# A change to a kernel

A Trainium2 kernel in raw Bass. Each change is traced through the code before it is run; then its result is given, and at the end why.

## The inputs

From the reference program:

~~~python
kernel_name = 'mk_recurrent_d2_jaxref_r8_963ed3'
~~~

The reference program's inputs, by name, type and shape:

~~~text
L0_attn_x: float32 [4, 1024, 128]
L0_attn_qkv_w: float32 [3072, 128]
L0_attn_out_w: float32 [128, 1024]
L0_attn_bias_p: float32 [16, 1, 1]
L0_attn_bias_a: float32 [16, 1, 1]
L0_attn_rope_freqs: float32 [32]
L0_ffn_attn_nw: float32 [128]
L0_ffn_attn_nb: float32 [128]
L0_ffn_wg: float32 [128, 8]
L0_ffn_inter_w: float32 [8, 128, 512]
L0_ffn_inter_b: float32 [8, 512]
L0_ffn_output_w: float32 [8, 512, 128]
L0_ffn_output_b: float32 [8, 128]
L0_ffn_res_inter_w: float32 [128, 512]
L0_ffn_res_inter_b: float32 [512]
L0_ffn_res_output_w: float32 [512, 128]
L0_ffn_res_output_b: float32 [128]
L0_ffn_res_coef: float32 [128, 2]
L1_attn_q_w: float32 [128, 128]
L1_attn_k_w: float32 [128, 128]
L1_attn_v_w: float32 [128, 128]
L1_attn_o_w: float32 [128, 128]
L1_attn_cs_w1: float32 [32, 128]
L1_attn_cs_b1: float32 [32]
L1_attn_cs_w2: float32 [16, 32]
L1_attn_cs_b2: float32 [16]
L1_attn_decay_params: float32 [16, 8]
L1_ffn_gate_W: float32 [8, 128]
L1_ffn_gate_b: float32 [8]
L1_ffn_wi_W: float32 [512, 128]
L1_ffn_wi_b: float32 [512]
L1_ffn_wo_W: float32 [128, 512]
L1_ffn_wo_b: float32 [128]
L1_ffn_lora_A: float32 [8, 4, 128]
L1_ffn_lora_B: float32 [8, 512, 4]
~~~

## The kernel

This version passes the check below. Parts that the changes do not touch are left out, as marked.

~~~python
from contextlib import ExitStack
import math
import concourse.bass as bass
from concourse import mybir
ALU = mybir.AluOpType
ACT = mybir.ActivationFunctionType
AX_X = mybir.AxisListType.X
F32 = mybir.dt.float32
BF16 = mybir.dt.bfloat16
I32 = mybir.dt.int32
U32 = mybir.dt.uint32
P = 128
B, S, D = 4, 1024, 128
NT = B * S // P
BT = S // P
H, DH = 16, 64
# ... lines 17 to 19 left out
CAP = B * S // E
SCALE = 1.0 / math.sqrt(DH)
ER = E * R
NZ = E + ER
NV = BT
RING = 4
DMA = 16
CH = 512
# ... lines 28 to 31 left out
TAB = 2 * S - P
FLEN = 2 * S
# ... lines 34 to 46 left out
def row_stats(v, ch, src, st, b, eps, sem_var):
# ... lines 48 to 53 left out
    n = slice(b * BT, b * BT + BT)
# ... lines 55 to 66 left out
def prepare(nc, K, io, sb, ps, sem):
# ... lines 68 to 91 left out
    hT = [sb(f"res_hidden_t{i}", [P, FT, CH]) for i in range(2)]
# ... lines 93 to 95 left out
    tp = [ps(f"prep_t{i}", [P, 2 * CH]) for i in range(2)]
    logit_bank, counts = ps("logit_ps", [P, CH]), ps("count_ps", [P, 2, NT, E])
    lps = logit_bank[:, 0:NT * (E + 2)].rearrange("p (t e) -> p t e", e=E + 2)
    pre, tot = counts[:, 0], counts[:, 1]
    op = [ps(f"res_out_ps{i}", [P, CH // P, D]) for i in range(2)]
    CT = CH // P
    NR = NT // CT
    X, XN, A, AT = K.XN, K.XN, K.SACC, sb("a_t", [P, B * S])
    vt = [sb(f"v_parts_a{i}", [P, H, 2, DH], BF16) for i in range(2)]
    v32 = [hT[0][:, c, :].rearrange("p (h d) -> p h d", d=DH) for c in range(2)]
# ... lines 106 to 108 left out
    vw = [(K.COS, K.SIN)[i // 2][:, i % 2, :].bitcast(BF16).rearrange("p (h a d) -> p h a d", a=2, d=DH) for i in range(4)]
    vb_ready, vb_hi, vb_lo, vb_wr = sem("vb_ready"), sem("vb_hi"), sem("vb_lo"), [sem(f"vb_wr{s}") for s in range(4)]
    vb_ps = [logit_bank[:].rearrange("p (h d) -> p h d", d=DH),
             counts[:].rearrange("p a t e -> p (a t e)").rearrange("p (h d) -> p h d", d=DH)]
    def v_tiles(n):
        return range(n - 1, n) if n >= 1 else range(0)
    def v_ps(c):
        return op[c][:].rearrange("p t d -> p (t d)").rearrange("p (h d) -> p h d", d=DH)
    def v_heads(c):
        return slice(c * H // 2, c * H // 2 + H // 2)
# ... lines 119 to 122 left out
    def hidden_ps(i):
        return tp[i // 2][:, i % 2 * CH:i % 2 * CH + CH]
# ... lines 125 to 130 left out
    with nc.Block() as block:
# ... lines 132 to 200 left out
        def _(v):
            ch = Chain(v, dve_own)
            def stats(b):
                n = slice(b * BT, b * BT + BT)
# ... lines 205 to 217 left out
            def affine(b):
                n = slice(b * BT, b * BT + BT)
# ... lines 220 to 279 left out
        def _(pe):
            def v_rows(t):
                pe.wait_ge(K.wv_in, DMA)
                pe.wait_ge(tr_out, turned_by("xn", t // BT))
                for c in range(2):
                    if t >= 1:
                        pe.wait_ge(va_taken, 2 * t + c - 1)
                    pe.matmul(op[c][:].rearrange("p t d -> p (t d)"), K.XNT[:, t * P:t * P + P],
                              K.wv[:, c * CH:c * CH + CH], start=True, stop=True).then_inc(va_ready, 1)
            pe.wait_ge(ident_ready, 1)
            def logits(b):
                pe.wait_ge(tr_out, turned_by("a", b))
                for t in range(b * BT, b * BT + BT):
                    mm = pe.matmul(lps[:, t, :], AT[:, t * P:t * P + P], wgc[:], start=True, stop=True)
                if b == B - 1:
                    mm.then_inc(logit_ready, 1)
            for n, (kind, b) in enumerate(turns):
# ... lines 297 to 300 left out
                for t in range(BT):
                    mm = pe.transpose(tp[n % 2][:, t * P:t * P + P], src[:, b * BT + t, :], K.ident[:])
                mm.then_inc(tr_ready, 1)
# ... lines 304 to 313 left out
            def hidden(j, i):
                if j >= 1:
                    pe.wait_ge(h_out, FT * (j - 1) + i + 1)
                pe.matmul(hidden_ps(i), w1r[:, i * P:i * P + P], AT[:, j * CH:j * CH + CH],
                          start=True, stop=True).then_inc(h_ready, 1)
            def out(j, i):
# ... lines 320 to 322 left out
                elif i == 0:
                    pe.wait_ge(va_taken, 2 * NV)
                pe.wait_ge(h_out, FT * j + i + 1)
                for c in range(CT):
                    mm = pe.matmul(op[s][:, c, :], hT[s][:, i, c * P:c * P + P], w2r[:, i, :],
                                   start=(i == 0 and c == 0), stop=(i == FT - 1), skip_group_check=True)
                if i == FT - 1:
                    mm.then_inc(o_ready, 1)
            def late(t):
                if t is None:
                    return
                for c in range(2):
                    if t >= 1:
                        pe.wait_ge(vb_lo, 2 * t + c - 1)
                    elif c == 0:
                        pe.wait_ge(idx_ready, 1)
                    pe.matmul(vb_ps[c].rearrange("p h d -> p (h d)"), K.XNT[:, (NV + t) * P:(NV + t + 1) * P],
                              K.wv[:, c * CH:c * CH + CH], start=True, stop=True).then_inc(vb_ready, 1)
# ... lines 341 to 364 left out
        def _(act):
# ... lines 366 to 383 left out
            for n, (kind, b) in enumerate(turns):
                dst = K.XNT if kind == "xn" else AT
                act.wait_ge(tr_ready, n + 1)
                rows = dst[:, b * S:b * S + S]
                act.copy(rows if kind == "a" else rows[:, ::-1], tp[n % 2][:]).then_inc(tr_out, 1)
# ... lines 389 to 419 left out
            for j in range(NR):
# ... lines 421 to 429 left out
                elif j < NR - 1:
# ... lines 431 to 448 left out
def experts(nc, K, io, sb, ps, sem):
# ... lines 450 to 453 left out
    pos, ang, tn = sb("pos", [P, S]), sb("ang", [P, S]), sb("turns", [P, S])
# ... lines 455 to 468 left out
    hp = [ps(f"hid_ps{i}", [P, CH]) for i in range(4)]
    op = [ps(f"out_ps{i}", [P, CAP // P, D]) for i in range(2)]
    tp = [ps(f"dt_ps{i}", [P, CH]) for i in range(2)]
# ... lines 472 to 474 left out
    with nc.Block() as block:
        @block.sync
        def _(sp):
# ... lines 478 to 480 left out
            for i in range(P // (DH // 2)):
# ... lines 482 to 497 left out
        def _(g):
            g.iota(pos[:], pattern=[[1, S]], base=0, channel_multiplier=0,
                   allow_small_or_imprecise_dtypes=True).then_inc(pos_made, 1)
            g.iota(dist[:], pattern=[[1, FLEN]], base=-(S - 1), channel_multiplier=0,
# ... lines 502 to 505 left out
            for h in range(2):
                g.wait_ge(pos_made, 5 + h)
                g.memset(sign[h * DH:h * DH + DH // 2, :], -1.0).then_inc(pos_made, 1)
        @block.tensor
        def _(pe):
            def turn(e):
# ... lines 512 to 514 left out
                for c in range(CT):
                    mm = pe.transpose(tp[e % 2][:, c * P:c * P + P], dx[e % RING][:, c, :], K.ident[:])
                mm.then_inc(dt_ready, 1)
# ... lines 518 to 525 left out
            def out(e):
# ... lines 527 to 529 left out
                for i in range(FT):
                    pe.wait_ge(h_out, FT * e + i + 1)
                    for c in range(CT):
                        mm = pe.matmul(op[s][:, c, :], hT[s][:, i, c * P:c * P + P], w2[e % RING][:, i, :],
                                       start=(i == 0 and c == 0), stop=(i == FT - 1), skip_group_check=True)
                mm.then_inc(o_ready, 1)
# ... lines 536 to 562 left out
        def _(v):
# ... lines 564 to 569 left out
            def residual(b):
                n = slice(b * BT, b * BT + BT)
# ... lines 572 to 601 left out
            for e in range(E):
# ... lines 603 to 607 left out
                elif e == B:
# ... lines 609 to 616 left out
def project(nc, K, io, sb, ps, sem):
    qk_ready, pair, turned = sem("qk_ready"), sem("pair"), sem("rope_turned")
# ... lines 619 to 622 left out
    t1 = [sb(f"rope_cos{i}", [P, 2, CH]) for i in range(2)]
    rq = [sb(f"rotated{i}", [P, 2, CH]) for i in range(4)]
    parts = [sb(f"qk_parts{i}", [P, 4, CH], BF16) for i in range(4)]
    pp = [ps(f"proj_ps{i}", [P, 4, CH]) for i in range(2)]
    NC = S // CH
    XNT = K.XNT
# ... lines 629 to 642 left out
    def rope(v, gi, j):
        c, s, r = j % NC, j % 2, j % 4
        cs = slice(c * CH, c * CH + CH)
        q4 = pp[s][:].rearrange("p (k w) c -> p k w c", w=2)
        v.wait_ge(qk_ready, gi * NJ + (j + 1))
        v.tensor_tensor(q4[:, :, 1, :], q4[:, :, 1, :], SIN[:, :, cs], ALU.mult).then_inc(turned, 1)
        v.tensor_tensor(t1[s][:], q4[:, :, 0, :], COS[:, :, cs], ALU.mult).then_inc(turned, 1)
        v.wait_ge(lo_ready, gi * NJ + max(j, 1))
        v.wait_ge(turned, gi * (2 * NJ) + 2 * (j + 1))
        v.tensor_tensor(rq[r][:], q4[:, :, 1, :], t1[s][:], ALU.add).then_inc(pair, 1)
    def hi_part(act, gi, j):
        s = j % 4
        act.wait_ge(pair, gi * NJ + (j + 3))
# ... lines 656 to 661 left out
    def write(act, gi, j):
        b, c, s = j // NC, j % NC, j % 4
        act.wait_ge(lo_ready, gi * NJ + (j + 2 + LEAD))
        act.dma_start(K.qkscr[bass.ds(gi + b * G, 1), :, :, c * CH:c * CH + CH].rearrange("o p k c -> (o p) k c"),
                      parts[s][:]).then_inc(qk_wr[s], DMA)
    with nc.Block() as block:
        @block.sync
        def _(sp):
            with sp.Fori(0, G // 2 - 1) as gh:
                for r in range(2):
                    sp.wait_ge(qk_ready, gh * (2 * NJ) + (r + 1) * NJ)
                    sp.dma_start(wqk[r][:], io["wqk"][bass.ds(gh * 2 + (r + 2), 1)].rearrange("o p k m -> (o p) k m")).then_inc(wqk_in[r], DMA)
            for s in range(4):
                sp.wait_ge(qk_wr[s], DMA * NJ // 4 + 1)
            for s in range(2):
                load_scores_in(sp, K, 0, s)
                for k in range(4):
                    load_table(sp, K, 0, s, k)
        @block.gpsimd
        def _(g):
            def gather(t):
                g.indirect_dma_start(out=K.MOE[:, t, :], out_offset=None, in_=K.eout,
                                     in_offset=bass.IndirectOffsetOnAxis(K.gather_idx[:, t:t + 1], 0),
                                     bounds_check=E * CAP - 1, oob_is_err=False).then_inc(gath, DMA)
            def mix(b):
                n = slice(b * BT, b * BT + BT)
                g.tensor_tensor(K.MOE[:, n, :], K.MOE[:, n, :], last_axis(K.coef_moe[:, n], D), ALU.mult).then_inc(mixed, 1)
            def mix_in(b):
                n = slice(b * BT, b * BT + BT)
                g.wait_ge(mixed, b + 1)
                g.tensor_tensor(K.G0[:, n, :], K.G0[:, n, :], K.MOE[:, n, :], ALU.add).then_inc(mix_ready, 1)
            for gi in range(G):
                for j, b, c in jobs():
                    lo_part(g, gi, j)
                    n = gi * NJ + j
                    if n == 0:
                        for s in range(2):
                            g.wait_ge(K.e_wr[s], DMA * E // 2)
                    if n < 3 * NT // 2:
                        if n % 3 < 2:
                            gather(n // 3 * 2 + n % 3)
                    elif n % 2 == 0:
                        k = (n - 3 * NT // 2) // 2
                        if k == 0:
                            g.wait_ge(gath, DMA * NT)
                        (mix, mix_in)[k % 2](k // 2)
        @block.vector
        def _(v):
            for _ in range(2):
                v.nop().then_inc(pair, 1)
            v.nop().then_inc(lo_ready, LEAD + 1)
            with v.Fori(0, G) as gi:
                for j, b, c in jobs():
                    rope(v, gi, j)
        @block.scalar
        def _(act):
            for s in range(4):
                act.nop().then_inc(qk_wr[s], 1)
            def step(gi, u, there):
                if there(u + LEAD):
                    hi_part(act, gi, u + LEAD)
                if there(u):
                    write(act, gi, u)
            run_jobs(act, step)
            act.wait_ge(mix_ready, B)
            act.activation(K.G0[:], K.G0[:], ACT.Silu).then_inc(g0_ready, 1)
            for s in range(4):
                act.wait_ge(qk_wr[s], G * (DMA * NJ // 4) + 1)
        @block.tensor
        def _(pe):
            with pe.Fori(0, G // 2) as gh:
                for r in range(2):
                    pe.wait_ge(wqk_in[r], gh * DMA + DMA)
                    for j, b, c in jobs():
                        s = j % 2
                        pe.wait_ge(pair, gh * (2 * NJ) + (r * NJ + j + 1))
                        x, lo = XNT[:, b * S:b * S + S], c * CH
                        for i in range(4):
                            rows = x[:, S - lo - CH:S - lo][:, ::-1] if i < 2 else x[:, lo:lo + CH]
                            mm = pe.matmul(pp[s][:, i, :], wqk[r][:, i, :], rows, start=True, stop=True)
                        mm.then_inc(qk_ready, 1)
def load_scores_in(sp, K, ix, s):
    q = K.qkscr[bass.ds(ix % B * G + ix // B, 1)].rearrange("o p k c -> (o p) k c")
    rows = slice(s * DH, s * DH + DH)
    sp.dma_start(K.QS[s][0:DH, :], q[rows, 0, :]).then_inc(K.qk_in[s], DMA)
# ... lines 747 to 754 stand in the diff
    sp.dma_start(K.TB[s][:, k * n:k * n + n], tab).then_inc(K.tab_in[s], DMA)
def attend(nc, K, io, sb, ps, sem):
    qk_in, tab_in = K.qk_in, K.tab_in
    v_in, wo_in = [sem(f"av_in{s}") for s in range(2)], sem("aw_in")
    s_ready, biased, exped = sem("s_ready"), sem("biased"), sem("exped")
    turned, hi_act, hi_dve = sem("turned"), sem("hi_by_act"), sem("hi_by_dve")
    low_made, lo_in = sem("low_made"), [sem(f"lo_in{i}") for i in range(4)]
# ... lines 762 to 768 stand in the diff
    NP, NL = 4, 4
    PR = [sb(f"probs{i}", [P, S]) for i in range(NP)]
    LQ = [sb(f"probs_lo{i}", [P, S], BF16) for i in range(NL)]
    ident16 = sb("ident_bf16", [P, P], BF16)
    PT = sb("probs_t_hi", [P, 2 * BT, BT, P], BF16)
    LO = sb("probs_t_lo", [P, 2 * BT, BT, P], BF16)
    WB = sb("wo_parts", [P, 2, H, P], BF16)
    OH = [sb(f"out_t_hi{i}", [P, CH], BF16) for i in range(2)]
    OL = [sb(f"out_t_lo{i}", [P, CH], BF16) for i in range(2)]
    SH = sb("share", [P, 4, D])
    ot_hi, wo_ready = [sem(f"ot_hi{c}") for c in range(2)], sem("wo_ready")
    neg_max, row_sum = sb("neg_max", [P, 16]), sb("row_sum", [P, 16])
    inv = sb("inv_sum", [P, 16])
    gate = sb("wait_holder", [P, 2])
    sp_ = [ps(f"score_ps{i}", [P, S]) for i in range(2)]
    tp = [ps(f"turn_ps{i}", [P, BT, P], BF16) for i in range(2)]
    ov = [ps(f"pv_ps{i}", [P, 4, P]) for i in range(2)]
    PRB = [PR[i][:].bitcast(BF16)[:, 1::2] for i in range(NP)]
    def by_dve(n):
        return n % 2 == 1
    def copied(eng, it, n):
        if by_dve(n):
            eng.wait_ge(hi_dve, at(it, BT, (n + 1) // 2))
        else:
            eng.wait_ge(hi_act, at(it, BT, n // 2 + 1))
# ... lines 794 to 800 stand in the diff
            step(0, u, lambda x: 0 <= x < U)
        with eng.Fori(0, NI - 1) as it:
            for u in range(U):
                step(it, u, lambda x: True)
        for u in range(U):
            step(NI - 1, u, lambda x: x < U)
# ... lines 807 to 813 stand in the diff
                row = H * 2 * DH
                v = bass.AP(tensor=K.vscr.tensor, offset=(ix % B) * (BT * P * row) + ((ix // B) * 2 + s) * (2 * DH),
                            ap=[[row, P], [P * row, BT], [1, 2 * DH]])
                sp.dma_start(VV[s][:], v).then_inc(v_in[s], DMA)
            def lo_turn(it, n):
                r = n % U
                sp.wait_ge(low_made, at(it, U, n + 1))
                if n % BT == 0 and not (isinstance(it, int) and it == 0):
                    sp.wait_ge(pv_ready, at(it, 2, n // BT - 1))
                sp.sem_inc(add_begun, 1)
                sp.dma_start(LO[:, r, :, :], LQ[n % NL][:], transpose=True).then_inc(lo_in[n % NL], DMA)
            def units(g, b, last=False):
                it = g * B + b
                for n in range(U):
                    lo_turn(it, n)
                    s = n // BT
                    if n % BT == 2 and not (isinstance(it, int) and it == 0):
                        sp.wait_ge(op_ready, at(it, 4, 2 * (s + 1) - 4))
                        load_v(it, s)
                    if n in LOADS and not (last and b == B - 1):
                        s = LOADS.index(n)
                        sp.wait_ge(s_ready, at(it, U, BT * (s + 1)))
                        sp.wait_ge(biased, at(it, U, BT * (s + 1)))
                        load_scores_in(sp, K, it + 1, s)
                    if LOADS[0] < n <= LOADS[0] + 4 and b == B - 1 and not last:
                        load_table(sp, K, g + 1, 0, n - LOADS[0] - 1)
                    k = n + U - LOADS[1] - 1
                    if k < 4 and b == 0 and not (isinstance(it, int) and it == 0):
                        load_table(sp, K, g, 1, k)
            for s in range(2):
                load_v(0, s)
            sp.dma_start(WO[:], io["wo2"].rearrange("h p m -> p h m")).then_inc(wo_in, DMA)
            for b in range(B):
                units(0, b)
            with sp.Fori(1, G - 1) as g:
                for b in range(B):
                    units(g, b)
            for b in range(B):
# ... lines 852 to 869 stand in the diff
                    copied(pe, it, n - 2)
                for k in range(BT):
                    mm = pe.transpose(tp[n % 2][:, k, :], PRB[n % NP][:, k * P:k * P + P], ident16[:])
                mm.then_inc(turned, 1)
            def by_v(it, hh, j):
                h = hh % 2
                if j == 0:
                    pe.wait_ge(v_in[h], at(it, DMA, DMA * (hh // 2 + 1)))
                    copied(pe, it, BT * hh + BT - 2)
                    copied(pe, it, BT * hh + BT - 1)
                if j == HI_STEPS:
                    for i in range(NL):
                        pe.wait_ge(lo_in[i], at(it, DMA * U // NL, DMA * BT // NL * (hh + 1)))
                i = j // 2
                if j == 0 or j == 2:
                    pe.wait_ge(scaled, at(it, 4, 2 * hh + i + 1))
                for k in range(j % 2 * 4, j % 2 * 4 + 4):
                    if j < HI_STEPS:
                        r = BT * h + 4 * i
                        mm = pe.matmul(ov[i][:], VV[h][:, k, :], PT[:, r:r + 4, k, :], start=(k == 0),
                                       stop=False, skip_group_check=True)
                    else:
                        for c in range(2):
                            r = BT * h + 4 * c
                            mm = pe.matmul(ov[c][c * DH:c * DH + DH], VV[h][:, k, 0:DH], LO[:, r:r + 4, k, :],
                                           start=False, stop=(k == BT - 1), skip_group_check=True)
                if j == V_STEPS - 1:
                    mm.then_inc(pv_ready, 1)
            def out(it, hh):
                w = it // B * 2 + hh % 2
                pe.wait_ge(wo_ready, 2)
                w_hi, w_lo = [WB[:, i, bass.ds(w, 1), :].rearrange("p o m -> p (o m)") for i in range(2)]
                for c in range(2):
                    pe.wait_ge(ot_ready[c], at(it, 2, hh + 1))
                    for k in range(4):
                        q = slice(k * P, k * P + P)
                        pe.matmul(ov[c][:, k, :], OH[c][:, q], w_hi, start=(k == 0), stop=False, skip_group_check=True)
                        pe.matmul(ov[c][:, k, :], OH[c][:, q], w_lo, start=False, stop=False, skip_group_check=True)
                        mm = pe.matmul(ov[c][:, k, :], OL[c][:, q], w_hi, start=False, stop=True, skip_group_check=True)
# ... lines 909 to 918 stand in the diff
                    by_v(it, n // BT, n % BT)
            pe.wait_ge(zeroed, 2)
            run(pe, step)
        @block.vector
        def _(v):
            def bias_max(it, n):
                s, t = n // BT % 2, n % BT
                v.wait_ge(s_ready, at(it, U, n + 1))
                if t == 0:
                    v.wait_ge(tab_in[s], (it + n // U) // B * (4 * DMA) + 4 * DMA)
                if not (isinstance(it, int) and it == 0 and n < 2):
                    v.wait_ge(exped, at(it, U, n - 1))
                j = t * P
                v.memset(gate[:, n % 2:n % 2 + 1], 0.0)
                v.tensor_tensor_reduce(SB[n % 2][:], sp_[n % 2][:], TB[s][:, j:j + S], -1.0, 3.0e38,
                                       ALU.add, ALU.min, neg_max[:, n % 16:n % 16 + 1]).then_inc(biased, 1)
            def invert(it, hh):
                h = hh % 2
                v.wait_ge(exped, at(it, U, BT * (hh + 1)))
                v.wait_ge(scaled, at(it, 4, 2 * hh + 2))
                v.reciprocal(inv[:, BT * h:BT * h + BT], row_sum[:, BT * h:BT * h + BT]).then_inc(recip, 1)
            def split_wo():
                v.wait_ge(wo_in, DMA)
                v.tensor_copy(WB[:, 0, :, :], WO[:]).then_inc(wo_ready, 1)
                v.wait_ge(wo_ready, 1)
                v.tensor_tensor(WB[:, 1, :, :], WO[:], WB[:, 0, :, :], ALU.subtract).then_inc(wo_ready, 1)
            def untile(it, n):
                if n % BT == 1 and not (isinstance(it, int) and it == 0 and n < U):
                    v.wait_ge(pv_ready, at(it, 2, n // BT - 1))
                v.wait_ge(turned, at(it, U, n + 1))
                v.tensor_copy(PT[:, n % U, :, :], tp[n % 2][:]).then_inc(hi_dve, 1)
            def take_out(it, hh):
                v.wait_ge(pv_ready, at(it, 2, hh + 1))
                v.tensor_copy(OH[1][:], ov[1][:].rearrange("p t q -> p (t q)")).then_inc(ot_hi[1], 1)
                for c in range(2):
                    v.wait_ge(ot_hi[c], at(it, 2, hh + 1))
                    v.tensor_tensor(OL[c][:], ov[c][:].rearrange("p t q -> p (t q)"), OH[c][:],
                                    ALU.subtract).then_inc(ot_ready[c], 1)
            def scale_share(it, hh):
                h = hh % 2
                v.wait_ge(recip, at(it, 2, hh + 1))
                v.wait_ge(op_ready, at(it, 4, 2 * hh + 1))
                v.wait_ge(added, at(it, 2, hh + 1))
                v.tensor_tensor(SH[:], ov[0][:], last_axis(inv[:, BT * h:BT * h + 4], D), ALU.mult).then_inc(scaled, 1)
                v.wait_ge(op_ready, at(it, 4, 2 * hh + 2))
                v.wait_ge(scaled, at(it, 4, 2 * hh + 2))
                for k in range(4):
                    row = (it % B) * BT + 4 + k
                    acc = K.SACC[:, row, :] if isinstance(row, int) else K.SACC[:, bass.ds(row, 1), :].rearrange("p o d -> p (o d)")
                    ins = v.scalar_tensor_tensor(out=acc, in0=ov[1][:, k, :], scalar=inv[:, BT * h + 4 + k:BT * h + 5 + k],
                                                 in1=acc, op0=ALU.mult, op1=ALU.add)
                ins.then_inc(scaled, 1)
            def step(it, u, there):
                n = u + LV
                hh, j = n // BT, n % BT
                if isinstance(it, int) and it == 0 and u == 4 - LS:
                    split_wo()
                if there(n) and j == OUT_STEP:
# ... lines 977 to 983 stand in the diff
                if there(u + LT) and by_dve(u + LT):
                    untile(it, u + LT)
            v.memset(K.SACC[:], 0.0).then_inc(zeroed, 1)
            v.tensor_copy(ident16[:], K.ident[:]).then_inc(zeroed, 1)
            v.nop().then_inc(scaled, 2)
            run(v, step)
        @block.scalar
        def _(act):
            def exp(it, n):
                act.wait_ge(biased, at(it, U, n + 1))
                if not (isinstance(it, int) and it == 0 and n < NP):
                    act.wait_ge(turned, at(it, U, n - NP + 1))
                    act.wait_ge(low_made, at(it, U, n - NP + 1))
                m = n % 16
                if n % BT == 0 and not (isinstance(it, int) and it == 0 and n < U):
                    act.wait_ge(recip, at(it, 2, n // BT - 1))
                act.activation(PR[n % NP][:], SB[n % 2][:], ACT.Exp, bias=neg_max[:, m:m + 1], scale=-1.0,
                               accum_out=row_sum[:, m:m + 1]).then_inc(exped, 1)
            def untile(it, n):
                if n % BT == 0 and not (isinstance(it, int) and it == 0 and n < U):
                    act.wait_ge(pv_ready, at(it, 2, n // BT - 1))
                act.wait_ge(turned, at(it, U, n + 1))
                act.copy(PT[:, n % U, :, :], tp[n % 2][:]).then_inc(hi_act, 1)
            def take_out(it, hh):
                act.wait_ge(pv_ready, at(it, 2, hh + 1))
                act.copy(OH[0][:], ov[0][:].rearrange("p t q -> p (t q)")).then_inc(ot_hi[0], 1)
            def step(it, u, there):
                n = u + LV
                if there(n) and n % BT == OUT_STEP:
                    take_out(it, n // BT)
                if there(u + LE):
                    exp(it, u + LE)
                if there(u + LT) and not by_dve(u + LT):
                    untile(it, u + LT)
            run(act, step)
        @block.gpsimd
        def _(g):
            def low(it, n):
                g.wait_ge(exped, at(it, U, n + 1))
                if not (isinstance(it, int) and it == 0 and n < NL):
                    g.wait_ge(lo_in[n % NL], at(it, DMA * U // NL, DMA * (n // NL)))
                g.tensor_tensor(LQ[n % NL][:], PR[n % NP][:], PRB[n % NP], ALU.subtract).then_inc(low_made, 1)
            def add_share(it, h):
                g.wait_ge(scaled, at(it, 4, 2 * h + 3))
                g.sem_inc(add_begun, 1)
                row = (it % B) * BT
                acc = K.SACC[:, row:row + 4, :] if isinstance(row, int) else K.SACC[:, bass.ds(row, 4), :]
                g.tensor_tensor(acc, acc, SH[:], ALU.add).then_inc(added, 1)
            def step(it, u, there):
                if there(u + LT):
                    low(it, u + LT)
                if there(u) and u % BT == BT - 2:
                    add_share(it, u // BT)
            g.wait_ge(zeroed, 1)
            g.nop().then_inc(added, 1)
            run(g, step)
def recur(nc, K, io, sb, ps, sem):
    x_in = [sem("x_again_in"), sem("x_rest_in")]
    vo_in = sem("vo_in")
    w_in, base_ready = sem("rw_in"), sem("base_ready")
    var_ready, rstd_ready, half_ready = sem("var1_ready"), sem("rstd1_ready"), sem("half1_ready")
    xn_ready, made, kv_ready = sem("xn1_ready"), sem("made"), sem("kv_ready")
    scanned, weighed, weighed_used, s1_ready, s1_out = (sem("scanned"), sem("weighed"), sem("weighed_used"),
                                                        sem("s1_ready"), sem("s1_out"))
    own, pool_own, joined = sem("recur_dve"), sem("recur_pool"), sem("joined")
    aux_made, aux_out, lam_raw = sem("aux_made"), sem("aux_out"), sem("lam_raw")
    st = NormStats(sb, "ln1")
    neg_half = sb("neg_half1", [P, NT])
    prod = [sb(f"s0_g0_{i}", [P, BT, D]) for i in range(2)]
    lbf = sb("lora_b_f32", [3 * ER, F])
    wz, gb = sb("gate_lora_a", [P, NZ]), sb("gate_b", [P, E])
    ZL = sb("z_rows", [P, NT, NZ])
    io8, r1, hot, col = sb("iota8_1", [P, NT, E]), sb("route1_1", [P, NT, E]), sb("onehot1", [P, NT, E]), sb("cols1", [P, 2, NT])
    wz_in, iota_ready = sem("wz_in"), sem("iota1_ready")
    max_sub, exp_ready = sem("max1_sub"), sem("exp1_ready")
    wq, wk = sb("q_w", [P, P]), sb("k_w", [P, P])
# ... lines 1060 to 1063 left out
    QT, KT = sb("q_t", [P, 2, S]), sb("k_t", [P, 2, S])
    C1, LAM = sb("cs_hidden", [D // 4, S]), sb("lam", [P, 2, S])
    SC, WT = sb("state", [P, 2, S]), sb("q_state", [P, 2, S])
    pj = [ps(f"made_ps{i}", [P, S]) for i in range(2)]
    so = ps("s1_ps", [P, BT, P])
    ax = [ps(f"aux_ps{i}", [P, CH]) for i in range(2)]
# ... lines 1070 to 1076 left out
    AT = [(0, 2), (2, 4), (4, 5), (5, 6), (6, 7), (7, 8), (8, 10), (10, 11)]
# ... lines 1078 to 1082 left out
    with nc.Block() as block:
# ... lines 1084 to 1106 left out
        def _(v):
# ... lines 1108 to 1153 left out
            first = slice(0, BT)
# ... lines 1155 to 1173 left out
        def _(g):
# ... lines 1175 to 1178 left out
            def rstd(b):
                n = slice(b * BT, b * BT + BT)
                g.wait_ge(var_ready, b + 1)
                g.tensor_tensor(st.rstd[:, n], st.var[:, n], neg_half[:, n], ALU.pow).then_inc(rstd_ready, 1)
            def join(b):
                n = slice(b * BT, b * BT + BT)
# ... lines 1185 to 1208 left out
        def _(act):
# ... lines 1210 to 1214 left out
            def take_aux(b, i):
                kind, c = JOBS[i]
                src, half = ax[(NA * b + i) % 2], slice(c * CH, c * CH + CH)
                act.wait_ge(aux_made, NA * b + i + 1)
                if kind == "turn":
                    ins = act.copy(XNT[:, b * S + c * CH:b * S + c * CH + CH], src[:])
                elif kind == "c1":
                    ins = act.activation(C1[:, half], src[0:D // 4, :], ACT.Tanh, bias=c1b[:, 0:1])
                elif kind == "k":
# ... lines 1224 to 1226 left out
                elif kind == "c2":
# ... lines 1228 to 1233 left out
                elif kind == "q":
# ... lines 1235 to 1256 left out
        def _(pe):
            def made_rows(n):
# ... lines 1259 to 1261 left out
                for c in range(2):
                    half = slice(c * CH, c * CH + CH)
                    mm = pe.matmul(pj[n % 2][:, half], wv[:, f, :], XNT[:, b * S + c * CH:b * S + c * CH + CH],
                                   start=True, stop=True)
                mm.then_inc(made, 1)
            def aux(b, i):
# ... lines 1268 to 1272 left out
                x = XNT[:, b * S + c * CH:b * S + c * CH + CH]
                if kind == "turn":
                    if c == 0:
                        pe.wait_ge(xn_ready, b + 1)
                    for k in range(4):
                        mm = pe.transpose(dst[:, k * P:k * P + P], XN[:, b * BT + 4 * c + k, :], K.ident[:])
                elif kind == "c1":
                    pe.wait_ge(aux_out, job_end(b, "turn", c))
                    mm = pe.matmul(dst[0:D // 4, :], c1w[:], x, start=True, stop=True)
                elif kind == "c2":
                    pe.wait_ge(aux_out, job_end(b, "c1", c))
                    mm = pe.matmul(dst[:], c2w[:], C1[:, c * CH:c * CH + CH], start=True, stop=True)
                elif kind == "z":
                    for t in range(BT):
                        mm = pe.matmul(dst[:, t * NZ:t * NZ + NZ], XNT[:, (b * BT + t) * P:(b * BT + t + 1) * P], wz[:],
                                       start=True, stop=True)
                else:
                    mm = pe.matmul(dst[:], (wk if kind == "k" else wq)[:], x, start=True, stop=True)
                mm.then_inc(aux_made, 1)
            def share(n):
# ... lines 1293 to 1296 left out
                for t in range(BT):
                    mm = pe.matmul(so[:, t, :], WT[:, n % 2, t * P:t * P + P], wo[:, f, :],
                                   start=(f == 0 and t % 4 == 0), stop=(f == FE - 1), skip_group_check=True)
                mm.then_inc(weighed_used, 1)
# ... lines 1301 to 1317 left out
def finish(nc, K, io, sb, ps, sem):
# ... lines 1319 to 1322 left out
    ZT = sb("z_t_parts", [3 * ER, B * S], BF16)
    z_up = sem("z_up")
    hT = [sb(f"fhid{i}", [P, FT, CH]) for i in range(2)]
    Y = [sb(f"y{i}", [P, 4, D]) for i in range(2)]
    pb = [ps(f"fin_ps{i}", [P, CH]) for i in range(8)]
    NJ = NT // 4
    with nc.Block() as block:
# ... lines 1330 to 1338 left out
        def _(g):
            for j in range(NJ):
                g.wait_ge(mixed, j + 1)
                n = slice(4 * j, 4 * j + 4)
                g.tensor_tensor(K.X[:, n, :], K.X[:, n, :], K.S1[:, n, :], ALU.add).then_inc(x2_ready, 1)
        @block.tensor
        def _(pe):
            for j in range(NJ):
                for t in range(4):
                    mm = pe.transpose(pb[j][0:3 * ER, t * P:t * P + P], ZM[:, 4 * j + t, :], K.ident[:])
                mm.then_inc(zt_ready, 1)
            pe.wait_ge(zt_out, NJ)
            def hidden(j):
                for i in range(FT):
                    if j >= 1:
                        pe.wait_ge(h_out, FT * (j - 1) + i + 1)
                    pe.matmul(pb[i][:], wi[:, i * P:i * P + P], K.XNT[:, j * CH:j * CH + CH], start=True, stop=False)
                    pe.matmul(pb[i][:], lb[:, i * P:i * P + P], ZT[:, j * CH:j * CH + CH],
                              start=False, stop=True).then_inc(h_ready, 1)
            def out(j):
                s = j % 2
                o = pb[4 + s]
                if j >= 2:
                    pe.wait_ge(y_ready, j - 1)
                for i in range(FT):
                    pe.wait_ge(h_out, FT * j + i + 1)
                    for c in range(4):
                        mm = pe.matmul(o[:, c * P:c * P + P], hT[s][:, i, c * P:c * P + P], wo[:, i, :],
                                       start=(i == 0 and c == 0), stop=(i == FT - 1), skip_group_check=True)
                mm.then_inc(o_ready, 1)
            hidden(0)
            for j in range(NJ):
                if j + 1 < NJ:
                    hidden(j + 1)
                out(j)
        @block.scalar
        def _(act):
            for j in range(NJ):
                act.wait_ge(zt_ready, j + 1)
                act.copy(ZT[:, j * CH:j * CH + CH], pb[j][0:3 * ER, :]).then_inc(z_up, 1)
            def relu(j):
                for i in range(FT):
                    act.wait_ge(h_ready, FT * j + i + 1)
                    if j >= 2 and i == 0:
                        act.wait_ge(o_ready, j - 1)
                    act.activation(hT[j % 2][:, i, :], pb[i][:], ACT.Relu, bias=wib[:, i:i + 1]).then_inc(h_out, 1)
            def gate(j):
                act.wait_ge(y_ready, j + 1)
                act.activation(Y[j % 2][:], Y[j % 2][:], ACT.Silu).then_inc(g1_ready, 1)
            for j in range(NJ):
                relu(j)
                if j >= 1:
                    gate(j - 1)
            gate(NJ - 1)
        @block.vector
        def _(v):
            low = slice(2 * ER, 3 * ER)
            for j in range(NJ):
                v.wait_ge(z_up, j + 1)
                v.tensor_tensor(ZT[low, j * CH:j * CH + CH], pb[j][low, :], ZT[low, j * CH:j * CH + CH],
                                ALU.subtract).then_inc(zt_out, 1)
            for j in range(NJ):
                s, n = j % 2, slice(4 * j, 4 * j + 4)
                v.wait_ge(o_ready, j + 1)
                if j >= 2:
                    v.wait_ge(mixed, j - 1)
                v.tensor_tensor(Y[s][:], pb[4 + s][:].rearrange("p (t d) -> p t d", d=D), mid_axis(wob[:], 4),
                                ALU.add).then_inc(y_ready, 1)
                v.wait_ge(g1_ready, j + 1)
                v.tensor_tensor(K.S1[:, n, :], K.S1[:, n, :], Y[s][:], ALU.mult).then_inc(mixed, 1)
def program(nc, io):
    with ExitStack() as outer:
        def maker(stack):
            def sb(name, shape, dt=F32):
                return stack.enter_context(nc.sbuf_tensor(name, shape, dt))
            def ps(name, shape, dt=F32):
                return stack.enter_context(nc.psum_tensor(name, shape, dt))
            return sb, ps
        def sem(name):
            return outer.enter_context(nc.semaphore(name))
        sb, _ = maker(outer)
        K = Shared()
        K.ident = sb("ident", [P, P])
        K.G0, K.SACC = sb("g0", [P, NT, D]), sb("s0", [P, NT, D])
        K.disp = nc.dram_tensor("dispatch", [E * CAP, D], F32, kind="Internal").ap()
        K.eout = nc.dram_tensor("expert_rows", [E * CAP, D], F32, kind="Internal").ap()
        K.fscr = nc.dram_tensor("bias_by_distance", [H, FLEN], F32, kind="Internal").ap()
        K.vscr = nc.dram_tensor("v_parts", [NT, P, H, 2 * DH], BF16, kind="Internal").ap()
        K.qkscr = nc.dram_tensor("qk_parts", [B * G, P, 4, S], BF16, kind="Internal").ap()
        def run(block):
            with ExitStack() as own:
                block_sb, block_ps = maker(own)
                block(nc, K, io, block_sb, block_ps, sem)
        K.qk_in, K.tab_in = [[sem(f"{n}_in{s}") for s in range(2)] for n in ("aqk", "at")]
# ... lines 1433 to 1438 stand in the diff
            with ExitStack() as layer0:
                sb0, _ = maker(layer0)
                K.XNT = sb0("xn_t", [P, B * S])
                K.wv, K.wv_in = sb0("wv", [P, H * DH]), sem("wv_in")
                K.eo, K.e_wr = [sb0(f"expert_out{i}", [P, CAP // P, D]) for i in range(2)], [sem("e_wr0"), sem("e_wr1")]
                K.wqk, K.wqk_in = [sb0(f"wqk{i}", [P, 4, P]) for i in range(2)], [sem(f"wqk_in{i}") for i in range(2)]
                K.COS, K.SIN = sb0("cos_tables", [P, 2, S]), sb0("sin_tables", [P, 2, S])
                K.coef_moe, K.gather_idx = sb0("coef_moe", [P, NT]), sb0("gather_idx", [P, NT], U32)
                with ExitStack() as moe:
                    sb_moe, _ = maker(moe)
                    K.XN, K.coef_res = sb_moe("xn", [P, NT, D]), sb_moe("coef_res", [P, NT])
                    K.w1 = [sb_moe(f"w1_{i}", [P, F]) for i in range(RING)]
                    K.w2 = [sb_moe(f"w2_{i}", [P, FT, D]) for i in range(RING)]
                    K.dx = [sb_moe(f"dispatched{i}", [P, CAP // P, D]) for i in range(RING)]
                    K.w_in, K.d_in = [sem(f"w_in{s}") for s in range(RING)], [sem(f"d_in{s}") for s in range(RING)]
                    run(prepare)
                    run(experts)
                K.MOE = sb0("moe_rows", [P, NT, D])
                run(project)
            run(attend)
        K.X = sb("x1", [P, NT, D])
        K.XN, K.XNT, K.S1 = sb("xn1", [P, NT, D]), sb("xn1_t", [P, B * S]), sb("s1", [P, NT, D])
        K.lb, K.wi, K.wo1 = sb("lora_b_parts", [3 * ER, F], BF16), sb("wi", [P, F]), sb("wo_t", [P, FT, D])
        K.wib, K.wob = sb("wi_b", [P, FT]), sb("wo_b", [P, D])
        K.ZM, K.fin_in = sb("z_masked", [P, NT, 3 * ER]), sem("fin_in")
        run(recur)
        run(finish)
def layouts(inp):
    import numpy as np
    a = {k: np.ascontiguousarray(v) for k, v in inp.items()}
    c = np.ascontiguousarray
    qkv = a["L0_attn_qkv_w"].reshape(3, H, DH, D)
    def pair(w):
        return w.reshape(G, P, D).transpose(0, 2, 1)
    def swapped(w):
        return np.concatenate([w[:, DH // 2:], w[:, :DH // 2]], axis=1)
    wqk = np.stack([pair(qkv[0]), pair(swapped(qkv[0])), pair(qkv[1]), pair(swapped(qkv[1]))], axis=2)
    wo = a["L0_attn_out_w"].reshape(D, H, DH).transpose(1, 2, 0)
    wo2 = np.concatenate([wo, wo], axis=1)
    he = a["L1_attn_v_w"].reshape(H, 8, D)
    vrep = np.repeat(he.transpose(2, 1, 0)[:, :, :, None], 8, axis=3).reshape(D, 8, P)
    ow = a["L1_attn_o_w"].reshape(D, H, 8)
    orep = np.repeat(ow.transpose(1, 2, 0)[:, None], 8, axis=1).reshape(P, 8, D)
    cs2 = np.repeat(a["L1_attn_cs_w2"].T[:, :, None], 8, axis=2).reshape(D // 4, P)
    return dict(
        x=a["L0_attn_x"], wqk=c(wqk), wv=c(a["L0_attn_qkv_w"][2 * H * DH:].T), wo2=c(wo2),
        bias_p=a["L0_attn_bias_p"].reshape(H, 1), bias_a=a["L0_attn_bias_a"].reshape(H, 1), freqs=a["L0_attn_rope_freqs"],
        attn_nw=a["L0_ffn_attn_nw"], attn_nb=a["L0_ffn_attn_nb"], wg=a["L0_ffn_wg"], inter_w=a["L0_ffn_inter_w"],
        inter_b=c(a["L0_ffn_inter_b"].reshape(E, FT, P).transpose(2, 0, 1)), output_w=a["L0_ffn_output_w"], output_b=a["L0_ffn_output_b"],
        res_inter_w=a["L0_ffn_res_inter_w"], res_inter_b=c(a["L0_ffn_res_inter_b"].reshape(FT, P).T),
        res_output_w=a["L0_ffn_res_output_w"], res_output_b=a["L0_ffn_res_output_b"], res_coef=a["L0_ffn_res_coef"],
        q_w=c(a["L1_attn_q_w"].T), k_w=c(a["L1_attn_k_w"].T), v_w=c(vrep), o_w=c(orep), cs_w1=c(a["L1_attn_cs_w1"].T),
        cs_b1=a["L1_attn_cs_b1"].reshape(D // 4, 1), cs_w2=c(cs2),
        cs_b2=c(np.repeat(a["L1_attn_cs_b2"], 8).reshape(P, 1)), decay=a["L1_attn_decay_params"].reshape(P, 1),
        wz=c(np.concatenate([a["L1_ffn_gate_W"].T, a["L1_ffn_lora_A"].reshape(E * R, D).T], axis=1)),
        gate_b=a["L1_ffn_gate_b"], wi=c(a["L1_ffn_wi_W"].T), wi_b=c(a["L1_ffn_wi_b"].reshape(FT, P).T), wo_t=c(a["L1_ffn_wo_W"].T),
        wo_b=a["L1_ffn_wo_b"], lora_b=c(a["L1_ffn_lora_B"].transpose(0, 2, 1).reshape(E * R, F)),
    )
def kernel(**inputs):
    import numpy as np
    import concourse.bacc as bacc
    from concourse.bass_utils import run_bass_kernel_spmd
    nc = bacc.Bacc("TRN2", target_bir_lowering=False, num_devices=1)
    arrays, aps = {}, {}
    for name, a in layouts(inputs).items():
        arrays[f"in_{name}"] = a
        aps[name] = nc.dram_tensor(f"in_{name}", a.shape, mybir.dt.from_np(a.dtype), kind="ExternalInput").ap()
    aps["out"] = nc.dram_tensor("out_0", [B, S, D], F32, kind="ExternalOutput").ap()
    program(nc, aps)
    r = run_bass_kernel_spmd(nc, [arrays], core_ids=[0])
    return r.results[0]["out_0"]
~~~

## The check

Each version is built for the chip and then run in the instruction-level simulator with its race detector on. The run must end, and the outputs must be finite and agree with the reference within bounds. A version can fail by a data race, a semaphore race, a deadlock, NaN or inf, wrong values, a read of memory that it has not written, or a refusal by the build. The simulator fills memory that was never written with NaN and refuses most reads of bytes that still belong to an earlier tile. The race detector takes semaphore waits and drains, with what follows from them, as order. Queue order serves between TensorE's matmuls and transposes, except in the row-tile case below; on another engine it does not order a compute instruction's write after an earlier compute instruction's read, whatever the distance. It also counts as data races, when nothing orders them, two engines on one PSUM bank and 32-partition quadrant, reads included; two matmuls from different row tiles of one tiling mode into one bank and quadrant; and two Pool instructions in which different Q7 cores both read or both write the same 16 partitions, the cores being counted from each operand's start partition. A wait on an engine's compute instruction covers its earlier compute instructions. Most reads of SBUF or PSUM bytes last written under another tensor's name are refused, padding included.

## Change 1, to the kernel above

~~~diff
--- before.py
+++ after.py
@@ -747,8 +747,10 @@
     sp.dma_start(K.QS[s][DH:P, :], q[rows, 1, :]).then_inc(K.qk_in[s], DMA)
     sp.dma_start(K.KS[s][0:DH, :], q[rows, 2, :]).then_inc(K.qk_in[s], DMA)
     sp.dma_start(K.KS[s][DH:P, :], q[rows, 2, :]).then_inc(K.qk_in[s], DMA)
-    sp.dma_start(K.KL[s][0:DH, :], q[rows, 3, :]).then_inc(K.qk_in[s], DMA)
-    sp.dma_start(K.KL[s][DH:P, :], q[rows, 3, :]).then_inc(K.qk_in[s], DMA)
+    sp.dma_start(K.QX[s][DH:P, :], q[rows, 0, :]).then_inc(K.qk_in[s], DMA)
+    for c in range(2):
+        cols = slice(c * CH, c * CH + CH)
+        sp.dma_start(K.KL[s][c * DH:c * DH + DH, cols], q[rows, 3, cols]).then_inc(K.qk_in[s], DMA)
 def load_table(sp, K, g, s, k):
     n = TAB // 4
     tab = bass.AP(tensor=K.fscr.tensor, offset=(g * 2 + s) * FLEN + k * n, ap=[[1, P], [1, n]])
@@ -762,7 +764,7 @@
     pv_ready, ot_ready, op_ready, zeroed = sem("pv_ready"), [sem(f"ot_ready{c}") for c in range(2)], sem("op_ready"), sem("acc_zeroed")
     scaled, added, add_begun = sem("scaled"), sem("added"), sem("add_begun")
     recip = sem("recip")
-    QS, KS, KL, TB = K.QS, K.KS, K.KL, K.TB
+    QS, QX, KS, KL, TB = K.QS, K.QX, K.KS, K.KL, K.TB
     VV = [sb(f"v_hi_lo{s}", [P, BT, 2 * DH], BF16) for s in range(2)]
     WO = sb("wo_rows", [P, H, P])
     SB = [sb(f"scores{i}", [P, S]) for i in range(2)]
@@ -794,7 +796,7 @@
     NI = B * G
     U = 2 * BT
     LV = 2
-    LS, LE, LT = LV + 11, LV + 10, LV + 9
+    LS, LE, LT = LV + 12, LV + 11, LV + 9
     HI_STEPS, V_STEPS, OUT_STEP, PROJ_STEP = 4, 6, 6, 7
     def run(eng, step):
         for u in range(-LS, 0):
@@ -807,7 +809,7 @@
     def at(it, n, add):
         return it * n + add
     with nc.Block() as block:
-        LOADS = (BT, U - 1)
+        LOADS = (BT - 2, U - 2)
         @block.sync
         def _(sp):
             def load_v(ix, s):
@@ -852,18 +854,24 @@
                 units(G - 1, b, last=True)
         @block.tensor
         def _(pe):
+            halves = [slice(c * CH, c * CH + CH) for c in range(2)]
             def scores(it, n):
-                s, t, k = n // BT % 2, n % BT, n // U
-                if t == 0:
-                    pe.wait_ge(qk_in[s], at(it, 6 * DMA, 6 * DMA * (k + 1)))
+                s, k = n // BT % 2, n // U
+                if n % BT == 0:
+                    pe.wait_ge(qk_in[s], at(it, 7 * DMA, 7 * DMA * (k + 1)))
                 if not (isinstance(it, int) and it == 0 and n < 2):
                     pe.wait_ge(biased, at(it, U, n - 1))
-                o, q = sp_[n % 2], slice(t * P, t * P + P)
-                cs = [slice(c * CH, c * CH + CH) for c in range(2)]
-                for c in range(2):
-                    pe.matmul(o[:, cs[c]], QS[s][:, q], KS[s][:, cs[c]], start=True, stop=False)
-                    mm = pe.matmul(o[:, cs[c]], QS[s][:, q], KL[s][:, cs[c]], start=False, stop=True)
-                mm.then_inc(s_ready, 1)
+                q = slice(n % BT * P, n % BT * P + P)
+                for cs in halves:
+                    pe.matmul(sp_[n % 2][:, cs], QS[s][:, q], KS[s][:, cs], start=True, stop=False)
+            def low_keys(n):
+                s = n // BT % 2
+                for i in range(2):
+                    q = slice((n + i) % BT * P, (n + i) % BT * P + P)
+                    for c, cs in enumerate(halves):
+                        rows = slice(c * DH, c * DH + DH)
+                        mm = pe.matmul(sp_[i][:, cs], (QS, QX)[c][s][rows, q], KL[s][rows, cs], start=False, stop=True)
+                    mm.then_inc(s_ready, 1)
             def turn(it, n):
                 pe.wait_ge(exped, at(it, U, n + 1))
                 if not (isinstance(it, int) and it == 0 and n < 2):
@@ -909,10 +917,14 @@
                     mm.then_inc(op_ready, 1)
             def step(it, u, there):
                 n = u + LV
-                if there(u + LS):
+                pair = there(u + LS) and (u + LS) % 2 == 0
+                if pair:
                     scores(it, u + LS)
                 if there(u + LT):
                     turn(it, u + LT)
+                if pair:
+                    scores(it, u + LS + 1)
+                    low_keys(u + LS)
                 if there(n) and n % BT == PROJ_STEP:
                     out(it, n // BT)
                 if there(n) and n % BT < V_STEPS:
@@ -977,7 +989,7 @@
                     take_out(it, hh)
                 if there(u + LS):
                     bias_max(it, u + LS)
-                if there(n) and j == V_STEPS - 1:
+                if there(n) and j == HI_STEPS:
                     invert(it, hh)
                 if there(n) and j == PROJ_STEP:
                     scale_share(it, hh)
@@ -1433,6 +1445,7 @@
         with ExitStack() as heads:
             sb_in, _ = maker(heads)
             K.QS = [sb_in(f"q_hi_lo{s}", [P, S], BF16) for s in range(2)]
+            K.QX = [sb_in(f"q_hi_again{s}", [P, S], BF16) for s in range(2)]
             K.KS = [sb_in(f"k_hi_hi{s}", [P, S], BF16) for s in range(2)]
             K.KL = [sb_in(f"k_lo_lo{s}", [P, S], BF16) for s in range(2)]
             K.TB = [sb_in(f"bias_tab{s}", [P, TAB]) for s in range(2)]
~~~

### Trace

1. The diff, hunk by hunk.
 - `load_scores_in`: one DMA into `K.QX[s][64:128]`. The two `KL` DMAs become rows 0:64 with columns 0:512 and rows 64:128 with columns 512:1024. Semaphore `qk_in[s]`.
 - `attend` names: `QX` is bound.
 - `LS, LE, LT` go from 13, 12, 11 to 14, 13, 11.
 - `LOADS` goes from (8, 15) to (6, 14).
 - PE: `scores` keeps the K=128 matmuls with `KS`; new `low_keys` accumulates K=64 matmuls for two tiles into `sp_[0]`, `sp_[1]` and increments `s_ready` per tile.
 - PE `step`: scores are issued in pairs around `turn`.
 - DVE `step`: `invert` moves from j=5 to j=4.
 - Allocation: two `K.QX` tiles, [128, 1024] bf16, 2 KiB per partition each.

2. `load_scores_in` counts. The DMAs are QS two, KS two, QX one, KL two, which is seven. PE waits `at(it, 7 * DMA, 7 * DMA * (k + 1))`. At it=0, n=0 this is 112, supplied by the call in `project`. At n=16 it is 224, supplied by the first load for it+1. The count agrees.

3. Are all bytes read by `low_keys` written? For c=0 it reads `QS[s][0:64]` (q plane 0) and `KL[s][0:64, 0:512]`. For c=1 it reads `QX[s][64:128]` (plane 0) and `KL[s][64:128, 512:1024]`. Each is written under its own name. The unwritten QX rows 0:64 and the other KL quarters are never read. Both operands of each matmul start at the same partition, 0 or 64. The value lost is the low-query by low-key product, the smallest of the four bf16 split terms. That is a small rounding-level change.

4. Is there a PSUM conflict across row tiles? Row tile 0 writes only columns 0:512 of `sp_[i]`, the first bank; row tile 64 writes only columns 512:1024, the second. Two row tiles of the 64-row mode never share a bank here. The earlier `start=True` write is full-array, another tiling mode, so queue order serves. The Trainium skill says a first matmul with `first_mm` clears its bank's bits and later ones add. The intervening transposes go to `tp`, different banks, so the open group survives. This closes.

5. Parity of the pairs. The prologue has u=-14..-1, so even u gives n=0, 2, ..., 12 with partners to 13. Each main trip with u=0..15 gives n=14..29. The final trip gives n=14 and 15. `LS` is even, so every tile appears once.

6. Does pairing deadlock PE? At even u, `scores(u+15)` waits for `biased` to reach u+14, the tile u+13 handled in DVE step u-1. That tile's `s_ready` comes from PE step u-2. It also waits for `exped` of tile u+11, from ACT step u-2. `turn(u+11)` needs that same exp and the copy of tile u+9 in step u-2. Every dependency points to an earlier step. `bias_max(u+14)` in step u needs `low_keys` in PE step u, which precedes `out` and `by_v`. This closes.

7. `invert` at j=4 runs in DVE step 8hh+2. `exp(8hh+16)` runs in ACT step 8hh+3 and waits for `recip` to reach hh+1, which has been produced. `invert` still waits `exped` at 8(hh+1) and `scaled` at 2hh+2, with the initial nop giving 2. `scale_share(hh-1)` was in step 8hh-3. This closes.

8. `LOADS` and the score buffers. At SP n=6, `s_ready` and `biased` must reach 16it+8, so all of head 0's tiles are finished before its buffers are overwritten. At n=14 both must reach 16it+16. PE makes tiles 6 and 7 in step -8, while low(6) is in Pool step -5, so SP is not trapped. The buffers are refilled safely.

9. `LOADS` and the bias tables. For s=0: `if LOADS[0] < n <= LOADS[0] + 4 and b == B - 1 and not last:` gives n=7, 8, 9, 10 and k=0, 1, 2, 3. All four quarters arrive, after the `biased` wait at n=6.

10. For s=1 the lines are `k = n + U - LOADS[1] - 1` and `if k < 4 and b == 0 and not (isinstance(it, int) and it == 0):`. Before the change `LOADS[1]` was 15, so k = n and n=0..3 gave k=0..3. Now k = n + 16 - 14 - 1 = n + 1. At n=0 k is 1, at n=1 it is 2, at n=2 it is 3, at n=3 it is 4 and refused. Can quarter 0 come from n=15 of the preceding unit? There k = 16, not below 4, and `b == 0` would also refuse a unit with b=3. No other line calls `load_table` for s=1 except `project`, for g=0 only. So each group g≥1 gets three DMAs into `TB[1]`, never quarter 0.

11. What does the reader wait for? `v.wait_ge(tab_in[s], (it + n // U) // B * (4 * DMA) + 4 * DMA)` at t == 0. For g=0, s=1 the need is 64, and `project` gives 4*16 = 64. For global iteration 4 (g=1), tile 8 of head 1, the need is 1*64+64 = 128. Supplied: 64 + 3*16 = 112. In the loop this is it=3, n=24, and (3+1)//4 = 1, so the target is indeed 128.

12. Can a later group supply the missing 16? The next s=1 loads come in `units(2, 0)`, at it=8. SP reaches them only after `lo_turn` for it=4..7, which wait for `low_made`. Those need `exped`, which needs `biased` of the tile that DVE is stuck before. PE then also stops, since later scores need `biased`. Even inside unit it=4, SP stops at n=14 at the latest, where `biased` must reach 16*4+16, while DVE never biases tile 8 of it=4. The increment cannot arrive.

13. Other places. `QX` adds 4 KiB per partition. The attend tiles printed come to about 187 KiB, under the roughly 208 KiB usable; `experts` and `prepare` are partly left out, so their totals cannot be formed. `split_wo` at `u == 4 - LS` now fires at u=-10, still in the prologue, once.

14. Weighing. The first four iterations proceed with correct counts. Head 1 of group 1 then waits for 128 on a semaphore that stops at 112, on every schedule. The wait also prevents the stale quarter from being read, so wrong values do not come first. A build refusal over space or an unseen race is a small remainder. The forecast is a hang on `tab_in[1]`.

Verdict before the run: it deadlocks (chance of passing: 3 in 100).

### Result

The version deadlocked.

~~~text
DeadlockException: Deadlock detected!
simulate(): machine quiescent with 9 timeline(s) still parked — deadlock:
  Core 0: DVE waits for SP, SP waits for PL, PL waits for ACT, ACT waits for DVE.
  The program has branches, so an instruction said to be still to come may never run.
  Core 0: DVE is stuck at I-5175 (EventSemaphore, just before kernel.py:944): at_in1 (Sem103) is 112 and must be >= 128. SP I-3062 (DMACopy, kernel.py:757) adds 16 on each pass of its loop, and SP is stuck in that loop at I-3161; 5 more instructions would add to it.
  Core 0: SP is stuck at I-3161 (EventSemaphore, just before kernel.py:826): low_made (Sem201) is 72 and must be >= 73. PL I-5563 (TensorTensor, kernel.py:1037) adds 1 on each pass of its loop, and PL is stuck in that loop at I-5651; 20 more instructions would add to it.
  Core 0: PL is stuck at I-5651 (RegisterAlu, just before kernel.py:1037): exped (Sem197) is 72 and must be >= 73. ACT I-5366 (Activation, kernel.py:1012) adds 1 on each pass of its loop, and ACT is stuck in that loop at I-5455; 18 more instructions would add to it.
  Core 0: ACT is stuck at I-5455 (EventSemaphore, just before kernel.py:1012): biased (Sem196) is 72 and must be >= 73. DVE I-7533 (ISA, kernel.py:945) adds 1 on each pass of its loop, and DVE is stuck in that loop at I-5175; 17 more instructions would add to it.
  Core 0: PE is stuck at I-4622 (Matmult, kernel.py:866): biased (Sem196) is 72 and must be >= 73. DVE I-7533 (ISA, ke
~~~

## Trying a fix

Steps 10 to 12 found this fault: DVE's line shows `at_in1` at 112 against 128, step 11's sum, and 72 on the other counts is 16*4+8. The k line must again supply quarters 0 to 3 at n=0..3; no other printed `LOADS` use slips.

~~~diff
--- before.py
+++ after.py
@@ -840,5 +840,5 @@
                     if LOADS[0] < n <= LOADS[0] + 4 and b == B - 1 and not last:
                         load_table(sp, K, g + 1, 0, n - LOADS[0] - 1)
-                    k = n + U - LOADS[1] - 1
+                    k = n
                     if k < 4 and b == 0 and not (isinstance(it, int) and it == 0):
                         load_table(sp, K, g, 1, k)
~~~

With `k = n`, units with b=0 issue all four quarters at n=0..3, so `tab_in[1]` reaches 128 for group 1. The loads follow the preceding unit's `biased` wait at n=14, which releases `TB[1]`. SP needs only tile 3's low part, made in Pool step -8, before DVE needs the table in step -6. No space is added. The remaining risk is a race or rounding bound in later groups that the hang hid. Chance of passing: 90 in 100.

The patched version passed the check.

The run confirms that all four quarters now arrive and that no hidden race or bound stops the later groups; the patched version was not run on a chip. The patch cures the fault, adds no wait and keeps every part of the change. It forgoes issuing quarter 0 at n=15, which the move to n=14 allows.

"SP needs only tile 3's low part" is false: `lo_turn` at n=0 also waits for `pv_ready`, and n=2 for `op_ready`. Both come from the preceding unit's head 0, in PE steps -13 and -11.

## Why change 1 failed

The deciding rule is semaphore arithmetic in the code: a wait for at least a count ends only if the increments that make it up come from instructions reachable without passing that wait. What protected the loads before the change was `LOADS[1]` being `U - 1`, so that the n which starts the loads fell just after the wrap, inside the unit that has `b == 0`.

A chip would hang too (not run): the Trainium skill's page on debugging hangs names unsatisfiable semaphore waits as a cause.

The trace in hindsight. The forecast was right, by the true cause. Step 10 decided it, with steps 11 and 12. SP in fact stops at n=8, inside step 12's "n=14 at the latest".

Step 13 is slightly false: "about 187 KiB". The printed tiles alive in `attend`, with `g0`, `s0` and `ident`, recount to about 186 KiB. It rightly formed no totals for `experts` and `prepare`, whose lines are partly left out.

The patched version keeps the paired scores, the row-tile matmuls, the `QX` tiles and the earlier `invert`, so its pass settles the doubts of steps 3 to 8 and 13 for the checker only.

To carry over. When a constant that schedules loads moves, recompute every index derived from it over all trips, including the unit before the wrap, and compare the DMAs actually issued with the count the reader waits for.
